# A change to a kernel

A Trainium2 kernel in Tile. Each change is traced through the code before it is run; then its result is given, and at the end why.

## The inputs

From the reference program:

~~~python
kernel_name = 'mk_adj_preln_d2_adj_512_87f22c'
def setup_inputs(seed: int = 0):
    np.random.seed(seed)
    _w = jnp.asarray
    def _rec_inputs():
        import jax
        import jax.numpy as jnp
        _gk = jax.random.key(seed)
        x = -0.0002928 + 1 * jax.random.normal(jax.random.fold_in(_gk, 1), (64, 256, 512), jnp.float32)
        _w = (1.0 + jnp.arange(256, dtype=jnp.float32)) ** -0.5
        _w = _w / _w.mean()
        _pij = jnp.clip(0.015625 * _w[:, None] * _w[None, :], 0.0, 1.0)
        _a = jax.random.uniform(jax.random.fold_in(_gk, 2), (64, 256, 256)) < _pij
        adj = _a
        return x, adj
    x, adj = _rec_inputs()
    def _L0_gnn_setup():
        import jax, jax.numpy as jnp
        import numpy as np
        QUERY_DIM = 512
        HEADS = 4
        DIM_HEAD = 64
        INNER = HEADS * DIM_HEAD
        B, N = (4, 2048)
        key = jax.random.key(seed)
        ks = jax.random.split(key, 6)
        s = 1.0 / np.sqrt(QUERY_DIM)
        x = jax.random.normal(ks[0], (B, N, QUERY_DIM), dtype=jnp.float32)
        adjacency_mask = jax.random.randint(ks[1], (B, N, N), 0, 2) > 0
        Wq = jax.random.normal(ks[2], (QUERY_DIM, INNER), dtype=jnp.float32) * s
        Wk = jax.random.normal(ks[3], (QUERY_DIM, INNER), dtype=jnp.float32) * s
        Wv = jax.random.normal(ks[4], (QUERY_DIM, INNER), dtype=jnp.float32) * s
        Wo = jax.random.normal(ks[5], (INNER, QUERY_DIM), dtype=jnp.float32) * (1.0 / np.sqrt(INNER))
        bo = jnp.zeros((QUERY_DIM,), dtype=jnp.float32)
        return {'x': x, 'adjacency_mask': adjacency_mask, 'Wq': Wq, 'Wk': Wk, 'Wv': Wv, 'Wo': Wo, 'bo': bo}
    _L0_gnn_all = _L0_gnn_setup()
    _L0_gnn_in = {k: v for k, v in _L0_gnn_all.items() if k in ('Wq', 'Wk', 'Wv', 'Wo', 'bo', )}
    del _L0_gnn_all
    def _L1_gnn_setup():
        import jax, jax.numpy as jnp
        import numpy as np
        EMB = 512
        HEADS = 8
        HEAD_DIM = 64
        INNER = HEADS * HEAD_DIM
        B, S = (2, 2048)
        SCALE = HEAD_DIM ** (-0.5)
        MIN_SCORE = -1000000000.0
        LN_EPS = 1e-05
        key = jax.random.key(seed)
        ks = jax.random.split(key, 6)
        x = jax.random.normal(ks[0], (B, S, EMB), dtype=jnp.float32)
        graph_mask = jax.random.uniform(ks[1], (B, S, S)) < 0.05
        gamma = jnp.ones((EMB,), jnp.float32)
        beta = jnp.zeros((EMB,), jnp.float32)
        w_qkv = jax.random.normal(ks[2], (3 * INNER, EMB), jnp.float32) * EMB ** (-0.5)
        w_out = jax.random.normal(ks[3], (EMB, INNER), jnp.float32) * INNER ** (-0.5)
        b_out = jnp.zeros((EMB,), jnp.float32)
        return {'x': x, 'graph_mask': graph_mask, 'gamma': gamma, 'beta': beta, 'w_qkv': w_qkv, 'w_out': w_out, 'b_out': b_out}
    _L1_gnn_all = _L1_gnn_setup()
    _L1_gnn_in = {k: v for k, v in _L1_gnn_all.items() if k in ('gamma', 'beta', 'w_qkv', 'w_out', 'b_out', )}
    del _L1_gnn_all
    return {
        "x": x,
        "adj": adj,
        "L0_gnn_Wq": _L0_gnn_in["Wq"],
        "L0_gnn_Wk": _L0_gnn_in["Wk"],
        "L0_gnn_Wv": _L0_gnn_in["Wv"],
        "L0_gnn_Wo": _L0_gnn_in["Wo"],
        "L0_gnn_bo": _L0_gnn_in["bo"],
        "L1_gnn_gamma": _L1_gnn_in["gamma"],
        "L1_gnn_beta": _L1_gnn_in["beta"],
        "L1_gnn_w_qkv": _L1_gnn_in["w_qkv"],
        "L1_gnn_w_out": _L1_gnn_in["w_out"],
        "L1_gnn_b_out": _L1_gnn_in["b_out"],
    }
~~~

## The kernel

This version passes the check below.

~~~python
from contextlib import ExitStack
import concourse.bass as bass
import concourse.tile as tile
from concourse import mybir
from concourse.masks import make_identity
from concourse._compat import with_exitstack
FP = mybir.dt.float32
U8 = mybir.dt.uint8
AF = mybir.ActivationFunctionType
ALU = mybir.AluOpType
EPS = 1e-5
BIG = 1e30
SMAX = 3e38
@with_exitstack
def kernel_body(
    ctx: ExitStack,
    tc: tile.TileContext,
    x: bass.AP,
    adj: bass.AP,
    wq: bass.AP,
    wk: bass.AP,
    wv: bass.AP,
    wo: bass.AP,
    bo: bass.AP,
    gamma: bass.AP,
    beta: bass.AP,
    w_qkv: bass.AP,
    w_out: bass.AP,
    b_out: bass.AP,
    out: bass.AP,
):
    nc = tc.nc
    P = 128
    B, N, D = x.shape
    DH = 64
    G = 2
    NSTEP = B // G
    NIC = N // P
    NT = G * NIC
    T = G * N
    NC = D // P
    I0 = wq.shape[1]
    I1 = w_out.shape[1]
    PR0, PR1 = I0 // P, I1 // P
    SCALE = DH ** -0.5
    const = ctx.enter_context(tc.tile_pool(name="const", bufs=1))
    io = ctx.enter_context(tc.tile_pool(name="io", bufs=2))
    act = ctx.enter_context(tc.tile_pool(name="act", bufs=1))
    sm = ctx.enter_context(tc.tile_pool(name="sm", bufs=3))
    stat = ctx.enter_context(tc.tile_pool(name="stat", bufs=4))
    ps_sc = ctx.enter_context(tc.tile_pool(name="ps_sc", bufs=3, space=bass.MemoryType.PSUM))
    ps_pt = ctx.enter_context(tc.tile_pool(name="ps_pt", bufs=2, space=bass.MemoryType.PSUM))
    ps_mm = ctx.enter_context(tc.tile_pool(name="ps_mm", bufs=3, space=bass.MemoryType.PSUM))
    ident = const.tile([P, P], FP, name="ident")
    make_identity(nc, ident)
    offdiag = const.tile([P, NIC, N], FP, name="offdiag")
    nc.gpsimd.memset(offdiag, 1.0)
    for t in range(NIC):
        nc.gpsimd.tensor_scalar(
            offdiag[:, t, t * P:(t + 1) * P], ident, -1.0, 1.0, op0=ALU.mult, op1=ALU.add
        )
    mhalf = const.tile([P, NT], FP, name="mhalf")
    nc.gpsimd.memset(mhalf, -0.5)
    loaded = {}
    def load(s):
        xt = io.tile([P, NT, D], FP, name="xt", bufs=3)
        nc.sync.dma_start(xt, x[s * G:(s + 1) * G].rearrange("g (t p) d -> p (g t) d", p=P))
        ad = io.tile([P, NT, N], U8, name="ad")
        nc.sync.dma_start(ad, adj[s * G:(s + 1) * G].rearrange("g (t p) j -> p (g t) j", p=P))
        loaded[s] = (xt, ad)
    load(0)
    wqkv0 = const.tile([P, NC, 3, I0], FP, name="wqkv0")
    for k, w in enumerate((wq, wk, wv)):
        nc.scalar.dma_start(wqkv0[:, :, k, :], w.rearrange("(c p) o -> p c o", p=P))
    wo0 = const.tile([P, PR0, D], FP, name="wo0")
    nc.scalar.dma_start(wo0, wo.rearrange("(c p) o -> p c o", p=P))
    def row(v, name):
        t = const.tile([P, D], FP, name=name)
        nc.scalar.dma_start(t, bass.AP(tensor=v.tensor, offset=v.offset, ap=[[0, P], [1, D]]))
        return t
    bo_b = row(bo, "bo_b")
    bout_b = row(b_out, "bout_b")
    gb = const.tile([P, 2, NC], FP, name="gb")
    wqkv1 = const.tile([P, NC, 3 * I1], FP, name="wqkv1")
    wo1 = const.tile([P, PR1, D], FP, name="wo1")
    def late_weights():
        gbr = const.tile([2 * NC, P], FP, name="gbr")
        nc.scalar.dma_start(gbr[:NC], gamma.rearrange("(c p) -> c p", p=P))
        nc.scalar.dma_start(gbr[NC:], beta.rearrange("(c p) -> c p", p=P))
        pg = ps_mm.tile([P, 2, NC], FP, name="mm")
        nc.tensor.transpose(pg.rearrange("p a c -> p (a c)"), gbr, ident[:2 * NC, :2 * NC])
        nc.vector.tensor_copy(gb, pg)
        for src, dst in ((w_qkv, wqkv1), (w_out, wo1)):
            rows, nin = src.shape[0] // P, src.shape[1] // P
            for r0 in range(0, rows, 4):
                wr = act.tile([P, 4, src.shape[1]], FP, name="wr", tag=("h1", "oT1")[r0 // 4 % 2])
                nc.scalar.dma_start(wr, src[r0 * P:(r0 + 4) * P].rearrange("(r p) i -> p r i", p=P))
                for c in range(nin):
                    pw = ps_mm.tile([P, 4 * P], FP, name="mm")
                    for r in range(4):
                        nc.tensor.transpose(
                            pw[:, r * P:(r + 1) * P], wr[:, r, c * P:(c + 1) * P], ident
                        )
                    nc.vector.tensor_copy(dst[:, c, r0 * P:(r0 + 4) * P], pw)
    def moments(src, name):
        mv = stat.tile([P, NT, 2], FP, name=name)
        for t in range(NT):
            bs = stat.tile([P, 6], FP, name="bs")
            nc.vector.bn_stats(bs, src[:, t, :])
            nc.vector.bn_aggr(mv[:, t, :], bs)
        return mv
    def rsqrt(var, name):
        r = stat.tile([P, NT], FP, name=name)
        nc.gpsimd.tensor_tensor(r, var, mhalf, ALU.pow)
        return r
    def center_scale(dst, src, mv, r):
        for t in range(NT):
            nc.vector.tensor_scalar(
                dst[:, t, :], src[:, t, :], mv[:, t, 0:1], r[:, t:t + 1],
                op0=ALU.subtract, op1=ALU.mult,
            )
    def transposed(h, name, evacuate):
        hT = act.tile([P, NC, T], FP, name=name)
        for c in range(NC):
            ph = ps_mm.tile([P, T], FP, name="mm")
            for t in range(NT):
                nc.tensor.transpose(ph[:, t * P:(t + 1) * P], h[:, t, c * P:(c + 1) * P], ident)
            evacuate(hT[:, c, :], ph, c)
        return hT
    def project(hT, w, inner, lyr):
        pairs = inner // P
        qT = act.tile([P, pairs, T], FP, name=f"qT{lyr}")
        kT = act.tile([P, pairs, T], FP, name=f"kT{lyr}")
        v = act.tile([P, NT, inner], FP, name=f"v{lyr}")
        for pr in range(pairs):
            for k, dst in ((0, qT), (1, kT)):
                pp = ps_mm.tile([P, T], FP, name="mm")
                for c in range(NC):
                    nc.tensor.matmul(
                        pp, w(c, k)[:, pr * P:(pr + 1) * P], hT[:, c, :],
                        start=(c == 0), stop=(c == NC - 1),
                    )
                nc.scalar.copy(dst[:, pr, :], pp)
        for t in range(NT):
            pv = ps_mm.tile([P, T], FP, name="mm")
            for c in range(NC):
                nc.tensor.matmul(
                    pv[:, :inner], hT[:, c, t * P:(t + 1) * P], w(c, 2),
                    start=(c == 0), stop=(c == NC - 1),
                )
            nc.scalar.copy(v[:, t, :], pv[:, :inner])
        return qT, kT, v
    def probs(qT, kT, neg, g, pr):
        sc = [ps_sc.tile([P, NIC, N], FP, name="sc") for _ in range(2)]
        for ic in range(NIC):
            for e in range(2):
                rows = slice(e * DH, (e + 1) * DH)
                i0 = g * N + ic * P
                nc.tensor.matmul(
                    sc[e][:, ic, :], qT[rows, pr, i0:i0 + P], kT[rows, pr, g * N:(g + 1) * N],
                    start=True, stop=True,
                )
        pm = sm.tile([P, 2, NIC, N], FP, name="pm")
        st = stat.tile([P, 3, 2, NIC], FP, name="st")
        for e in range(2):
            for ic in range(NIC):
                nc.vector.tensor_tensor_reduce(
                    out=pm[:, e, ic, :], in0=sc[e][:, ic, :], in1=neg[:, g * NIC + ic, :],
                    scale=-SCALE, scalar=SMAX, op0=ALU.add, op1=ALU.min,
                    accum_out=st[:, 0, e, ic:ic + 1],
                )
                nc.scalar.activation(
                    pm[:, e, ic, :], pm[:, e, ic, :], AF.Exp,
                    bias=st[:, 0, e, ic:ic + 1], scale=-1.0,
                    accum_out=st[:, 1, e, ic:ic + 1],
                )
            nc.vector.reciprocal(st[:, 2, e, :], st[:, 1, e, :])
            for ic in range(NIC):
                nc.vector.tensor_scalar(
                    pm[:, e, ic, :], pm[:, e, ic, :], st[:, 2, e, ic:ic + 1], None, op0=ALU.mult
                )
        return pm
    def weigh(pm, v, oT, g, pr):
        pT = sm.tile([P, 2, NIC, N], FP, name="pT")
        for e in range(2):
            pp = ps_pt.tile([P, NIC, N], FP, name="pt")
            for jc in range(NIC):
                for ic in range(NIC):
                    nc.tensor.transpose(
                        pp[:, jc, ic * P:(ic + 1) * P], pm[:, e, ic, jc * P:(jc + 1) * P], ident
                    )
            nc.vector.tensor_copy(pT[:, e], pp)
        po = ps_mm.tile([P, T], FP, name="mm")
        for jc in range(NIC):
            for e in range(2):
                c0 = pr * P + e * DH
                nc.tensor.matmul(
                    po[e * DH:(e + 1) * DH, :N], v[:, g * NIC + jc, c0:c0 + DH], pT[:, e, jc, :],
                    start=(jc == 0), stop=(jc == NIC - 1),
                )
        nc.scalar.copy(oT[:, pr, g * N:(g + 1) * N], po[:, :N])
    def attend(qkv, neg, pairs, lyr):
        qT, kT, v = qkv
        oT = act.tile([P, pairs, T], FP, name=f"oT{lyr}")
        units = [(g, pr) for g in range(G) for pr in range(pairs)]
        pending = []
        for u in units:
            pending.append((probs(qT, kT, neg, *u), u))
            if len(pending) > 2:
                pm, w = pending.pop(0)
                weigh(pm, v, oT, *w)
        for pm, w in pending:
            weigh(pm, v, oT, *w)
        return oT
    def combine(oT, w, pairs, res):
        for t in range(NT):
            po = ps_mm.tile([P, T], FP, name="mm")
            for pr in range(pairs):
                nc.tensor.matmul(
                    po[:, :D], oT[:, pr, t * P:(t + 1) * P], w[:, pr, :],
                    start=(pr == 0), stop=(pr == pairs - 1),
                )
            nc.vector.tensor_tensor(res[:, t, :], po[:, :D], res[:, t, :], ALU.add)
    def prepare(s):
        xt, ad = loaded.pop(s)
        n0 = io.tile([P, NT, N], FP, name="n0")
        nc.gpsimd.tensor_scalar(n0, ad, -1.0, BIG, op0=ALU.add, op1=ALU.mult)
        n1 = io.tile([P, NT, N], FP, name="n1")
        for g in range(G):
            nc.gpsimd.tensor_tensor(
                n1[:, g * NIC:(g + 1) * NIC, :], n0[:, g * NIC:(g + 1) * NIC, :], offdiag, ALU.mult
            )
        mv = moments(xt, "mv0")
        ve = stat.tile([P, NT], FP, name="ve0")
        nc.vector.tensor_scalar(ve, mv[:, :, 1], EPS, None, op0=ALU.add)
        h = act.tile([P, NT, D], FP, name="h0")
        center_scale(h, xt, mv, rsqrt(ve, "r0"))
        for t in range(NT):
            nc.gpsimd.tensor_tensor(xt[:, t, :], xt[:, t, :], bo_b, ALU.add)
        hT = transposed(
            h, "hT0", lambda d, p, c: nc.scalar.activation(d, p, AF.Relu)
        )
        qkv = project(hT, lambda c, k: wqkv0[:, c, k, :], I0, 0)
        return xt, n0, n1, qkv
    def layer1_front(x1):
        mv = moments(x1, "mv1")
        ge = act.tile([P, NT, D], FP, name="h1")
        for t in range(NT):
            nc.vector.tensor_scalar(
                ge[:, t, :], x1[:, t, :], mv[:, t, 0:1], 0.0, op0=ALU.subtract, op1=ALU.max
            )
        mg = moments(ge, "mg")
        ve = stat.tile([P, NT], FP, name="ve1")
        nc.vector.tensor_scalar(ve, mv[:, :, 1], EPS, EPS, op0=ALU.add, op1=ALU.mult)
        nc.vector.tensor_tensor(ve, ve, mg[:, :, 1], ALU.add)
        center_scale(ge, ge, mg, rsqrt(ve, "r1"))
        for t in range(NT):
            nc.gpsimd.tensor_tensor(x1[:, t, :], x1[:, t, :], bout_b, ALU.add)
        return ge
    def layer1_project(ge):
        hT = transposed(
            ge, "hT1",
            lambda d, p, c: nc.vector.tensor_scalar(
                d, p, gb[:, 0, c:c + 1], gb[:, 1, c:c + 1], op0=ALU.mult, op1=ALU.add
            ),
        )
        return project(hT, lambda c, k: wqkv1[:, c, k * I1:(k + 1) * I1], I1, 1)
    cur = prepare(0)
    late_weights()
    if NSTEP > 1:
        load(1)
    for s in range(NSTEP):
        xt, n0, n1, qkv0 = cur
        oT0 = attend(qkv0, n0, PR0, 0)
        combine(oT0, wo0, PR0, xt)
        ge = layer1_front(xt)
        if s + 1 < NSTEP:
            cur = prepare(s + 1)
            if s + 2 < NSTEP:
                load(s + 2)
        qkv1 = layer1_project(ge)
        oT1 = attend(qkv1, n1, PR1, 1)
        combine(oT1, wo1, PR1, xt)
        nc.sync.dma_start(out[s * G:(s + 1) * G].rearrange("g (t p) d -> p (g t) d", p=P), xt)
_INS = ['x', 'adj', 'L0_gnn_Wq', 'L0_gnn_Wk', 'L0_gnn_Wv', 'L0_gnn_Wo', 'L0_gnn_bo',
        'L1_gnn_gamma', 'L1_gnn_beta', 'L1_gnn_w_qkv', 'L1_gnn_w_out', 'L1_gnn_b_out']
_OUTS = [((64, 256, 512), 'float32')]
def kernel(**inputs):
    import numpy as _np
    import concourse.bacc as _bacc
    import concourse.tile as _tile
    from concourse import mybir as _mybir
    from concourse.bass_utils import run_bass_kernel_spmd as _run
    nc = _bacc.Bacc("TRN2", target_bir_lowering=False, num_devices=1)
    arrays, args = {}, []
    for name in _INS:
        a = _np.ascontiguousarray(inputs[name])
        arrays[f"in_{name}_dram"] = a
        args.append(nc.dram_tensor(f"in_{name}_dram", a.shape, _mybir.dt.from_np(a.dtype), kind="ExternalInput").ap())
    for i, (shape, dtype) in enumerate(_OUTS):
        dt = _mybir.dt.from_np(_np.dtype(dtype))
        args.append(nc.dram_tensor(f"out_{i}_dram", shape, dt, kind="ExternalOutput").ap())
    with _tile.TileContext(nc) as tc:
        kernel_body(tc, *args)
    r = _run(nc, [arrays], core_ids=[0])
    got = tuple(r.results[0][f"out_{i}_dram"] for i in range(len(_OUTS)))
    return got[0]
~~~

## The check

Each version is built for the chip and then run in the instruction-level simulator with its race detector on. The run must end, and the outputs must be finite and agree with the reference within bounds. A version can fail by a data race, a semaphore race, a deadlock, NaN or inf, wrong values, a read of memory that it has not written, or a refusal by the build. The simulator fills memory that was never written with NaN and refuses most reads of bytes that still belong to an earlier tile. Tile gives a tile its slot at its first write; tiles of one tag take their slots in the order in which the code first writes them, while other ready work may be reordered; a deadlock over slots is found when the kernel is built. The race detector takes semaphore waits and drains, with what follows from them, as order. Queue order serves between TensorE's matmuls and transposes, except in the row-tile case below; on another engine it does not order a compute instruction's write after an earlier compute instruction's read, whatever the distance. It also counts as data races, when nothing orders them, two engines on one PSUM bank and 32-partition quadrant, reads included; two matmuls from different row tiles of one tiling mode into one bank and quadrant; and two Pool instructions in which different Q7 cores both read or both write the same 16 partitions, the cores being counted from each operand's start partition. A wait on an engine's compute instruction covers its earlier compute instructions. Most reads of SBUF or PSUM bytes last written under another tensor's name are refused, padding included.

## Change 1, to the kernel above

~~~diff
--- before.py
+++ after.py
@@ -44,13 +44,14 @@
     PR0, PR1 = I0 // P, I1 // P
     SCALE = DH ** -0.5
     const = ctx.enter_context(tc.tile_pool(name="const", bufs=1))
-    io = ctx.enter_context(tc.tile_pool(name="io", bufs=2))
+    io = ctx.enter_context(tc.tile_pool(name="io", bufs=3))
     act = ctx.enter_context(tc.tile_pool(name="act", bufs=1))
     sm = ctx.enter_context(tc.tile_pool(name="sm", bufs=3))
     stat = ctx.enter_context(tc.tile_pool(name="stat", bufs=4))
     ps_sc = ctx.enter_context(tc.tile_pool(name="ps_sc", bufs=3, space=bass.MemoryType.PSUM))
     ps_pt = ctx.enter_context(tc.tile_pool(name="ps_pt", bufs=2, space=bass.MemoryType.PSUM))
     ps_mm = ctx.enter_context(tc.tile_pool(name="ps_mm", bufs=3, space=bass.MemoryType.PSUM))
+    ctx.enter_context(tc.manual_schedule())
     ident = const.tile([P, P], FP, name="ident")
     make_identity(nc, ident)
     offdiag = const.tile([P, NIC, N], FP, name="offdiag")
@@ -61,96 +62,164 @@
         )
     mhalf = const.tile([P, NT], FP, name="mhalf")
     nc.gpsimd.memset(mhalf, -0.5)
-    loaded = {}
-    def load(s):
-        xt = io.tile([P, NT, D], FP, name="xt", bufs=3)
-        nc.sync.dma_start(xt, x[s * G:(s + 1) * G].rearrange("g (t p) d -> p (g t) d", p=P))
-        ad = io.tile([P, NT, N], U8, name="ad")
-        nc.sync.dma_start(ad, adj[s * G:(s + 1) * G].rearrange("g (t p) j -> p (g t) j", p=P))
-        loaded[s] = (xt, ad)
-    load(0)
     wqkv0 = const.tile([P, NC, 3, I0], FP, name="wqkv0")
-    for k, w in enumerate((wq, wk, wv)):
-        nc.scalar.dma_start(wqkv0[:, :, k, :], w.rearrange("(c p) o -> p c o", p=P))
     wo0 = const.tile([P, PR0, D], FP, name="wo0")
-    nc.scalar.dma_start(wo0, wo.rearrange("(c p) o -> p c o", p=P))
-    def row(v, name):
-        t = const.tile([P, D], FP, name=name)
-        nc.scalar.dma_start(t, bass.AP(tensor=v.tensor, offset=v.offset, ap=[[0, P], [1, D]]))
-        return t
-    bo_b = row(bo, "bo_b")
-    bout_b = row(b_out, "bout_b")
+    bo_b = const.tile([P, D], FP, name="bo_b")
+    bout_b = const.tile([P, D], FP, name="bout_b")
     gb = const.tile([P, 2, NC], FP, name="gb")
     wqkv1 = const.tile([P, NC, 3 * I1], FP, name="wqkv1")
     wo1 = const.tile([P, PR1, D], FP, name="wo1")
-    def late_weights():
+    def first_weights():
+        for k, w in enumerate((wq, wk, wv)):
+            nc.scalar.dma_start(wqkv0[:, :, k, :], w.rearrange("(c p) o -> p c o", p=P))
+        nc.scalar.dma_start(wo0, wo.rearrange("(c p) o -> p c o", p=P))
+        for v, t in ((bo, bo_b), (b_out, bout_b)):
+            nc.scalar.dma_start(t, bass.AP(tensor=v.tensor, offset=v.offset, ap=[[0, P], [1, D]]))
+    def gamma_beta():
         gbr = const.tile([2 * NC, P], FP, name="gbr")
         nc.scalar.dma_start(gbr[:NC], gamma.rearrange("(c p) -> c p", p=P))
         nc.scalar.dma_start(gbr[NC:], beta.rearrange("(c p) -> c p", p=P))
         pg = ps_mm.tile([P, 2, NC], FP, name="mm")
         nc.tensor.transpose(pg.rearrange("p a c -> p (a c)"), gbr, ident[:2 * NC, :2 * NC])
         nc.vector.tensor_copy(gb, pg)
+    def weight_loads():
+        blocks = []
+        tags = ("h1", "hT1", "qT1", "kT1")
         for src, dst in ((w_qkv, wqkv1), (w_out, wo1)):
-            rows, nin = src.shape[0] // P, src.shape[1] // P
-            for r0 in range(0, rows, 4):
-                wr = act.tile([P, 4, src.shape[1]], FP, name="wr", tag=("h1", "oT1")[r0 // 4 % 2])
+            for r0 in range(0, src.shape[0] // P, 4):
+                wr = act.tile([P, 4, src.shape[1]], FP, name="wr", tag=tags[len(blocks)])
                 nc.scalar.dma_start(wr, src[r0 * P:(r0 + 4) * P].rearrange("(r p) i -> p r i", p=P))
-                for c in range(nin):
-                    pw = ps_mm.tile([P, 4 * P], FP, name="mm")
-                    for r in range(4):
-                        nc.tensor.transpose(
-                            pw[:, r * P:(r + 1) * P], wr[:, r, c * P:(c + 1) * P], ident
-                        )
-                    nc.vector.tensor_copy(dst[:, c, r0 * P:(r0 + 4) * P], pw)
-    def moments(src, name):
-        mv = stat.tile([P, NT, 2], FP, name=name)
-        for t in range(NT):
-            bs = stat.tile([P, 6], FP, name="bs")
-            nc.vector.bn_stats(bs, src[:, t, :])
-            nc.vector.bn_aggr(mv[:, t, :], bs)
-        return mv
+                blocks.append((wr, dst, r0))
+        return blocks
+    def weight_block(wr, dst, r0, c):
+        pw = ps_mm.tile([P, 4 * P], FP, name="mm")
+        for r in range(4):
+            nc.tensor.transpose(pw[:, r * P:(r + 1) * P], wr[:, r, c * P:(c + 1) * P], ident)
+        nc.vector.tensor_copy(dst[:, c, r0 * P:(r0 + 4) * P], pw)
+    S = [dict() for _ in range(NSTEP)]
+    def load(s):
+        xt = io.tile([P, NT, D], FP, name="xt", bufs=4)
+        nc.sync.dma_start(xt, x[s * G:(s + 1) * G].rearrange("g (t p) d -> p (g t) d", p=P))
+        ad = io.tile([P, NT, N], U8, name="ad")
+        nc.sync.dma_start(ad, adj[s * G:(s + 1) * G].rearrange("g (t p) j -> p (g t) j", p=P))
+        S[s].update(xt=xt, ad=ad)
+    def mask0(s):
+        n0 = act.tile([P, NT, N], FP, name="n0")
+        nc.gpsimd.tensor_scalar(n0, S[s]["ad"], -1.0, BIG, op0=ALU.add, op1=ALU.mult)
+        S[s]["n0"] = n0
+    def mask1(s):
+        n1 = act.tile([P, NT, N], FP, name="n1")
+        nc.gpsimd.tensor_scalar(n1, S[s]["ad"], -1.0, BIG, op0=ALU.add, op1=ALU.mult)
+        for g in range(G):
+            v = n1[:, g * NIC:(g + 1) * NIC, :]
+            nc.gpsimd.tensor_tensor(v, v, offdiag, ALU.mult)
+        S[s]["n1"] = n1
+    def moments(mv, src, t):
+        bs = stat.tile([P, 6], FP, name="bs")
+        nc.vector.bn_stats(bs, src[:, t, :])
+        nc.vector.bn_aggr(mv[:, t, :], bs)
     def rsqrt(var, name):
-        r = stat.tile([P, NT], FP, name=name)
+        r = stat.tile([P, NT], FP, name=name, bufs=2)
         nc.gpsimd.tensor_tensor(r, var, mhalf, ALU.pow)
         return r
-    def center_scale(dst, src, mv, r):
+    def norm0_stats(s):
+        mv = stat.tile([P, NT, 2], FP, name="mv0", bufs=2)
+        for t in range(NT):
+            moments(mv, S[s]["xt"], t)
+        ve = stat.tile([P, NT], FP, name="ve0", bufs=2)
+        nc.vector.tensor_scalar(ve, mv[:, :, 1], EPS, None, op0=ALU.add)
+        S[s].update(mv=mv, r=rsqrt(ve, "r0"))
+    def norm0_apply(s):
+        xt, mv, r = S[s]["xt"], S[s]["mv"], S[s]["r"]
+        h = act.tile([P, NT, D], FP, name="h0")
         for t in range(NT):
             nc.vector.tensor_scalar(
-                dst[:, t, :], src[:, t, :], mv[:, t, 0:1], r[:, t:t + 1],
+                h[:, t, :], xt[:, t, :], mv[:, t, 0:1], r[:, t:t + 1],
                 op0=ALU.subtract, op1=ALU.mult,
             )
-    def transposed(h, name, evacuate):
-        hT = act.tile([P, NC, T], FP, name=name)
+        for t in range(NT):
+            nc.gpsimd.tensor_tensor(xt[:, t, :], xt[:, t, :], bo_b, ALU.add)
+        S[s]["h"] = h
+    def norm1_stats(s, t):
+        st, x1 = S[s], S[s]["xt"]
+        if t == 0:
+            st["mv"] = stat.tile([P, NT, 2], FP, name="mv1", bufs=2)
+            st["mg"] = stat.tile([P, NT, 2], FP, name="mg", bufs=2)
+            st["h"] = act.tile([P, NT, D], FP, name="h1")
+        moments(st["mv"], x1, t)
+        nc.vector.tensor_scalar(
+            st["h"][:, t, :], x1[:, t, :], st["mv"][:, t, 0:1], 0.0,
+            op0=ALU.subtract, op1=ALU.max,
+        )
+        moments(st["mg"], st["h"], t)
+        nc.gpsimd.tensor_tensor(x1[:, t, :], x1[:, t, :], bout_b, ALU.add)
+        if t == NT - 1:
+            ve = stat.tile([P, NT], FP, name="ve1", bufs=2)
+            nc.vector.tensor_scalar(ve, st["mv"][:, :, 1], EPS, EPS, op0=ALU.add, op1=ALU.mult)
+            nc.vector.tensor_tensor(ve, ve, st["mg"][:, :, 1], ALU.add)
+            st["r"] = rsqrt(ve, "r1")
+    def norm1_apply(s):
+        st = S[s]
+        for t in range(NT):
+            nc.vector.tensor_scalar(
+                st["h"][:, t, :], st["h"][:, t, :], st["mg"][:, t, 0:1], st["r"][:, t:t + 1],
+                op0=ALU.subtract, op1=ALU.mult,
+            )
+    def transpose_h(s, lyr, c):
+        st = S[s]
+        if c == 0:
+            st["hT"] = act.tile([P, NC, T], FP, name=f"hT{lyr}")
+        ph = ps_mm.tile([P, T], FP, name="mm")
+        for t in range(NT):
+            nc.tensor.transpose(ph[:, t * P:(t + 1) * P], st["h"][:, t, c * P:(c + 1) * P], ident)
+        if lyr == 0:
+            nc.scalar.activation(st["hT"][:, c, :], ph, AF.Relu)
+        else:
+            nc.vector.tensor_scalar(
+                st["hT"][:, c, :], ph, gb[:, 0, c:c + 1], gb[:, 1, c:c + 1],
+                op0=ALU.mult, op1=ALU.add,
+            )
+    def weight(lyr, c, k):
+        return wqkv0[:, c, k, :] if lyr == 0 else wqkv1[:, c, k * I1:(k + 1) * I1]
+    def project_qk(s, lyr, pr, k):
+        st, pairs = S[s], (PR0, PR1)[lyr]
+        key = f"{'qk'[k]}T{lyr}"
+        if pr == 0:
+            st[key] = act.tile([P, pairs, T], FP, name=key)
+        pp = ps_mm.tile([P, T], FP, name="mm")
         for c in range(NC):
-            ph = ps_mm.tile([P, T], FP, name="mm")
-            for t in range(NT):
-                nc.tensor.transpose(ph[:, t * P:(t + 1) * P], h[:, t, c * P:(c + 1) * P], ident)
-            evacuate(hT[:, c, :], ph, c)
-        return hT
-    def project(hT, w, inner, lyr):
-        pairs = inner // P
-        qT = act.tile([P, pairs, T], FP, name=f"qT{lyr}")
-        kT = act.tile([P, pairs, T], FP, name=f"kT{lyr}")
-        v = act.tile([P, NT, inner], FP, name=f"v{lyr}")
+            nc.tensor.matmul(
+                pp, weight(lyr, c, k)[:, pr * P:(pr + 1) * P], st["hT"][:, c, :],
+                start=(c == 0), stop=(c == NC - 1),
+            )
+        nc.scalar.copy(st[key][:, pr, :], pp)
+    def project_v(s, lyr, t):
+        st, inner = S[s], (I0, I1)[lyr]
+        if t == 0:
+            st[f"v{lyr}"] = act.tile([P, NT, inner], FP, name=f"v{lyr}")
+        pv = ps_mm.tile([P, T], FP, name="mm")
+        for c in range(NC):
+            nc.tensor.matmul(
+                pv[:, :inner], st["hT"][:, c, t * P:(t + 1) * P], weight(lyr, c, 2),
+                start=(c == 0), stop=(c == NC - 1),
+            )
+        nc.scalar.copy(st[f"v{lyr}"][:, t, :], pv[:, :inner])
+    def combine(s, lyr, t):
+        st, pairs, w = S[s], (PR0, PR1)[lyr], (wo0, wo1)[lyr]
+        po = ps_mm.tile([P, T], FP, name="mm")
         for pr in range(pairs):
-            for k, dst in ((0, qT), (1, kT)):
-                pp = ps_mm.tile([P, T], FP, name="mm")
-                for c in range(NC):
-                    nc.tensor.matmul(
-                        pp, w(c, k)[:, pr * P:(pr + 1) * P], hT[:, c, :],
-                        start=(c == 0), stop=(c == NC - 1),
-                    )
-                nc.scalar.copy(dst[:, pr, :], pp)
-        for t in range(NT):
-            pv = ps_mm.tile([P, T], FP, name="mm")
-            for c in range(NC):
-                nc.tensor.matmul(
-                    pv[:, :inner], hT[:, c, t * P:(t + 1) * P], w(c, 2),
-                    start=(c == 0), stop=(c == NC - 1),
-                )
-            nc.scalar.copy(v[:, t, :], pv[:, :inner])
-        return qT, kT, v
-    def probs(qT, kT, neg, g, pr):
+            nc.tensor.matmul(
+                po[:, :D], st[f"oT{lyr}"][:, pr, t * P:(t + 1) * P], w[:, pr, :],
+                start=(pr == 0), stop=(pr == pairs - 1),
+            )
+        nc.vector.tensor_tensor(st["xt"][:, t, :], po[:, :D], st["xt"][:, t, :], ALU.add)
+    def store(s):
+        nc.sync.dma_start(
+            out[s * G:(s + 1) * G].rearrange("g (t p) d -> p (g t) d", p=P), S[s]["xt"]
+        )
+    def scores(s, lyr, g, pr):
+        st = S[s]
+        qT, kT, neg = st[f"qT{lyr}"], st[f"kT{lyr}"], st[f"n{lyr}"]
         sc = [ps_sc.tile([P, NIC, N], FP, name="sc") for _ in range(2)]
         for ic in range(NIC):
             for e in range(2):
@@ -161,27 +230,31 @@
                     start=True, stop=True,
                 )
         pm = sm.tile([P, 2, NIC, N], FP, name="pm")
-        st = stat.tile([P, 3, 2, NIC], FP, name="st")
+        sa = stat.tile([P, 3, 2, NIC], FP, name="sa")
         for e in range(2):
             for ic in range(NIC):
                 nc.vector.tensor_tensor_reduce(
                     out=pm[:, e, ic, :], in0=sc[e][:, ic, :], in1=neg[:, g * NIC + ic, :],
                     scale=-SCALE, scalar=SMAX, op0=ALU.add, op1=ALU.min,
-                    accum_out=st[:, 0, e, ic:ic + 1],
+                    accum_out=sa[:, 0, e, ic:ic + 1],
                 )
                 nc.scalar.activation(
                     pm[:, e, ic, :], pm[:, e, ic, :], AF.Exp,
-                    bias=st[:, 0, e, ic:ic + 1], scale=-1.0,
-                    accum_out=st[:, 1, e, ic:ic + 1],
-                )
-            nc.vector.reciprocal(st[:, 2, e, :], st[:, 1, e, :])
+                    bias=sa[:, 0, e, ic:ic + 1], scale=-1.0,
+                    accum_out=sa[:, 1, e, ic:ic + 1],
+                )
+        st["pm", lyr, g, pr] = pm, sa
+    def normalise(s, lyr, g, pr):
+        pm, sa = S[s]["pm", lyr, g, pr]
+        nc.vector.reciprocal(sa[:, 2], sa[:, 1])
+        for e in range(2):
             for ic in range(NIC):
                 nc.vector.tensor_scalar(
-                    pm[:, e, ic, :], pm[:, e, ic, :], st[:, 2, e, ic:ic + 1], None, op0=ALU.mult
-                )
-        return pm
-    def weigh(pm, v, oT, g, pr):
-        pT = sm.tile([P, 2, NIC, N], FP, name="pT")
+                    pm[:, e, ic, :], pm[:, e, ic, :], sa[:, 2, e, ic:ic + 1], None, op0=ALU.mult
+                )
+    def turn(s, lyr, g, pr):
+        pm, _ = S[s].pop(("pm", lyr, g, pr))
+        pT = sm.tile([P, 2, NIC, N], FP, name="pT", bufs=2)
         for e in range(2):
             pp = ps_pt.tile([P, NIC, N], FP, name="pt")
             for jc in range(NIC):
@@ -189,99 +262,96 @@
                     nc.tensor.transpose(
                         pp[:, jc, ic * P:(ic + 1) * P], pm[:, e, ic, jc * P:(jc + 1) * P], ident
                     )
-            nc.vector.tensor_copy(pT[:, e], pp)
+            if e == 0:
+                nc.vector.tensor_copy(pT[:, e], pp)
+            else:
+                nc.scalar.copy(pT[:, e], pp)
+        S[s]["pT", lyr, g, pr] = pT
+    def weigh(s, lyr, g, pr):
+        st, pT = S[s], S[s].pop(("pT", lyr, g, pr))
+        if f"oT{lyr}" not in st:
+            st[f"oT{lyr}"] = act.tile([P, (PR0, PR1)[lyr], T], FP, name=f"oT{lyr}")
         po = ps_mm.tile([P, T], FP, name="mm")
         for jc in range(NIC):
             for e in range(2):
                 c0 = pr * P + e * DH
                 nc.tensor.matmul(
-                    po[e * DH:(e + 1) * DH, :N], v[:, g * NIC + jc, c0:c0 + DH], pT[:, e, jc, :],
-                    start=(jc == 0), stop=(jc == NIC - 1),
-                )
-        nc.scalar.copy(oT[:, pr, g * N:(g + 1) * N], po[:, :N])
-    def attend(qkv, neg, pairs, lyr):
-        qT, kT, v = qkv
-        oT = act.tile([P, pairs, T], FP, name=f"oT{lyr}")
-        units = [(g, pr) for g in range(G) for pr in range(pairs)]
-        pending = []
-        for u in units:
-            pending.append((probs(qT, kT, neg, *u), u))
-            if len(pending) > 2:
-                pm, w = pending.pop(0)
-                weigh(pm, v, oT, *w)
-        for pm, w in pending:
-            weigh(pm, v, oT, *w)
-        return oT
-    def combine(oT, w, pairs, res):
-        for t in range(NT):
-            po = ps_mm.tile([P, T], FP, name="mm")
-            for pr in range(pairs):
-                nc.tensor.matmul(
-                    po[:, :D], oT[:, pr, t * P:(t + 1) * P], w[:, pr, :],
-                    start=(pr == 0), stop=(pr == pairs - 1),
-                )
-            nc.vector.tensor_tensor(res[:, t, :], po[:, :D], res[:, t, :], ALU.add)
-    def prepare(s):
-        xt, ad = loaded.pop(s)
-        n0 = io.tile([P, NT, N], FP, name="n0")
-        nc.gpsimd.tensor_scalar(n0, ad, -1.0, BIG, op0=ALU.add, op1=ALU.mult)
-        n1 = io.tile([P, NT, N], FP, name="n1")
-        for g in range(G):
-            nc.gpsimd.tensor_tensor(
-                n1[:, g * NIC:(g + 1) * NIC, :], n0[:, g * NIC:(g + 1) * NIC, :], offdiag, ALU.mult
-            )
-        mv = moments(xt, "mv0")
-        ve = stat.tile([P, NT], FP, name="ve0")
-        nc.vector.tensor_scalar(ve, mv[:, :, 1], EPS, None, op0=ALU.add)
-        h = act.tile([P, NT, D], FP, name="h0")
-        center_scale(h, xt, mv, rsqrt(ve, "r0"))
-        for t in range(NT):
-            nc.gpsimd.tensor_tensor(xt[:, t, :], xt[:, t, :], bo_b, ALU.add)
-        hT = transposed(
-            h, "hT0", lambda d, p, c: nc.scalar.activation(d, p, AF.Relu)
-        )
-        qkv = project(hT, lambda c, k: wqkv0[:, c, k, :], I0, 0)
-        return xt, n0, n1, qkv
-    def layer1_front(x1):
-        mv = moments(x1, "mv1")
-        ge = act.tile([P, NT, D], FP, name="h1")
-        for t in range(NT):
-            nc.vector.tensor_scalar(
-                ge[:, t, :], x1[:, t, :], mv[:, t, 0:1], 0.0, op0=ALU.subtract, op1=ALU.max
-            )
-        mg = moments(ge, "mg")
-        ve = stat.tile([P, NT], FP, name="ve1")
-        nc.vector.tensor_scalar(ve, mv[:, :, 1], EPS, EPS, op0=ALU.add, op1=ALU.mult)
-        nc.vector.tensor_tensor(ve, ve, mg[:, :, 1], ALU.add)
-        center_scale(ge, ge, mg, rsqrt(ve, "r1"))
-        for t in range(NT):
-            nc.gpsimd.tensor_tensor(x1[:, t, :], x1[:, t, :], bout_b, ALU.add)
-        return ge
-    def layer1_project(ge):
-        hT = transposed(
-            ge, "hT1",
-            lambda d, p, c: nc.vector.tensor_scalar(
-                d, p, gb[:, 0, c:c + 1], gb[:, 1, c:c + 1], op0=ALU.mult, op1=ALU.add
-            ),
-        )
-        return project(hT, lambda c, k: wqkv1[:, c, k * I1:(k + 1) * I1], I1, 1)
-    cur = prepare(0)
-    late_weights()
-    if NSTEP > 1:
-        load(1)
+                    po[e * DH:(e + 1) * DH, :N], st[f"v{lyr}"][:, g * NIC + jc, c0:c0 + DH],
+                    pT[:, e, jc, :], start=(jc == 0), stop=(jc == NIC - 1),
+                )
+        nc.scalar.copy(st[f"oT{lyr}"][:, pr, g * N:(g + 1) * N], po[:, :N])
+    PERIOD = 86.0
+    events = []
+    def at(period, place, fn, *args):
+        events.append((period * PERIOD + place, len(events), fn, args))
+    GROUP, HALF, TURN = 3.4, 1.7, 0.43
+    SLOT = PERIOD / 12
     for s in range(NSTEP):
-        xt, n0, n1, qkv0 = cur
-        oT0 = attend(qkv0, n0, PR0, 0)
-        combine(oT0, wo0, PR0, xt)
-        ge = layer1_front(xt)
-        if s + 1 < NSTEP:
-            cur = prepare(s + 1)
-            if s + 2 < NSTEP:
-                load(s + 2)
-        qkv1 = layer1_project(ge)
-        oT1 = attend(qkv1, n1, PR1, 1)
-        combine(oT1, wo1, PR1, xt)
-        nc.sync.dma_start(out[s * G:(s + 1) * G].rearrange("g (t p) d -> p (g t) d", p=P), xt)
+        at(s - 3, 20.0, load, s)
+        p = s - 2
+        at(p, 40.0, norm0_stats, s)
+        at(p, 50.0, norm0_apply, s)
+        at(p, 58.0, mask0, s)
+        place = 63.5
+        for c in range(NC):
+            at(p, place, transpose_h, s, 0, c)
+            place += TURN
+        for pr in range(PR0):
+            for k in range(2):
+                at(p, place, project_qk, s, 0, pr, k)
+                place += GROUP
+        for t in range(NT):
+            at(p, place, project_v, s, 0, t)
+            place += HALF
+        p = s - 1
+        units = [(g, pr) for g in range(G) for pr in range(PR0)]
+        for i, (g, pr) in enumerate(units):
+            u = i * SLOT + 0.2
+            at(p, u, scores, s, 0, g, pr)
+            at(p, u + 2.0, normalise, s, 0, g, pr)
+            at(p, u + 4.5, turn, s, 0, g, pr)
+            at(p, u + SLOT + 1.5, weigh, s, 0, g, pr)
+        for t in range(NT):
+            at(p, 43.0 + t * HALF, combine, s, 0, t)
+            at(p, 43.5 + t * HALF, norm1_stats, s, t)
+        at(p, 60.0, norm1_apply, s)
+        p = s
+        place = 0.0
+        for c in range(NC):
+            at(p, place, transpose_h, s, 1, c)
+            place += TURN
+        for k in range(2):
+            at(p, place, project_qk, s, 1, 0, k)
+            place += GROUP
+        at(p, 12.0, mask1, s)
+        place = 22.2
+        for t in range(NT):
+            at(p, place, project_v, s, 1, t)
+            place += GROUP
+        for pr in range(1, PR1):
+            if pr == 2:
+                place += 4 * HALF
+            for k in range(2):
+                at(p, place, project_qk, s, 1, pr, k)
+                place += GROUP
+        units = [(0, 0), (1, 0), (0, 1), (1, 1), (0, 2), (0, 3), (1, 2), (1, 3)]
+        for i, (g, pr) in enumerate(units):
+            u = (4 + i) * SLOT + 0.2
+            at(p, u, scores, s, 1, g, pr)
+            at(p, u + 2.0, normalise, s, 1, g, pr)
+            at(p, u + 4.5, turn, s, 1, g, pr)
+            at(p, u + SLOT + 1.5, weigh, s, 1, g, pr)
+        for t in range(NT):
+            at(p + 1, 8.5 + t * GROUP, combine, s, 1, t)
+        at(p + 1, 22.3, store, s)
+    at(-3, 21.0, first_weights)
+    blocks = []
+    at(-2, 10.0, lambda: blocks.extend(weight_loads()))
+    at(-1, 20.0, gamma_beta)
+    for i in range(16):
+        at(-1, 22.0 + 0.5 * i, lambda i=i: weight_block(*blocks[i // 4], i % 4))
+    for _, _, fn, args in sorted(events, key=lambda e: e[:2]):
+        fn(*args)
 _INS = ['x', 'adj', 'L0_gnn_Wq', 'L0_gnn_Wk', 'L0_gnn_Wv', 'L0_gnn_Wo', 'L0_gnn_bo',
         'L1_gnn_gamma', 'L1_gnn_beta', 'L1_gnn_w_qkv', 'L1_gnn_w_out', 'L1_gnn_b_out']
 _OUTS = [((64, 256, 512), 'float32')]
~~~

### Trace

1. The diff, in order.
   - `io` goes from 2 to 3 bufs, and `tc.manual_schedule()` is entered.
   - Constant tiles are declared first. Their DMAs move into `first_weights`, `gamma_beta` and `weight_loads` (tags h1, hT1, qT1, kT1).
   - `load` gives `xt` four bufs and `ad` three. `n0` and `n1` move to `act` (one buf each), and `n1` is now computed from `ad` and masked in place.
   - Norm, transpose, projection, combine and store become small functions keyed by `S[s]`. The stat tags get bufs=2.
   - `probs` splits into `scores` and `normalise`. `weigh` splits into `turn` and `weigh`, with pT at 2 bufs and one evacuation on the scalar engine.
   - The driver becomes a list of events sorted by `period * 86 + place`.

2. Is there SBUF space? Per partition:
   - const: 512+2048+16+12288+4096+2048+2048+32+24576+8192+512 = 56368.
   - io: 4*8192 + 3*1024 = 35840.
   - act: n0, n1, qT0, kT0, v0 and oT0 at 4096 each = 24576; h0, h1, hT0, hT1, qT1, kT1, v1 and oT1 at 8192 each = 65536; together 90112.
   - sm: 3*4096 + 2*4096 = 20480.
   - The sum is 202800, plus about 1 KiB of stats. The Trainium skill, page "SBUF — State Buffer", leaves about 208 KiB = 212992, so it fits. PSUM is 3+2+3 = 8 banks.

3. Weights. `first_weights` is at -3*86+21. `weight_loads` is at -2*86+10 and makes four blocks (three of w_qkv, one of w_out), each [P,4,512] = 8192 bytes, matching its tag. The sixteen `weight_block` calls run at -86+22 to -86+29.5. h1 of step 0 is first written at -86+43.5, and hT1, qT1 and kT1 at 0 or later. `gamma_beta` at -86+20 precedes its reader at 0. All are written before use.

4. Layer 0 of step s. Stats are at (s-2, 40), h0 at 50, n0 at 58, transposes at 63.5 to 64.79, q/k at 65.22 to 75.42, and v at 78.82 to 83.92. Scores follow at (s-1, 0.2), 7.37, 14.53 and 21.7. The last weigh is at 30.37, and combine at 43 to 48.1. Does n0 get overwritten too early? n0 of step s is written at (s-2, 58), and the scores reading step s-1's n0 end at (s-2, 21.7). It closes. qT0, kT0, v0 and oT0 close by the same numbers.

5. Layer 1 of step s. Transposes are at (s, 0) to 1.29, q/k pair 0 at 1.72 and 5.12, and v at 22.2, 25.6, 29.0 and 32.4. Pair 1 is at 35.8 and 39.2, pair 2 at 49.4 and 52.8, and pair 3 at 56.2 and 59.6. Scores start at 28.87; pair 1 first appears at 43.2, pair 2 at 57.53 and pair 3 at 64.7. Every operand precedes its reader. The last weigh is at 87.7, so (s+1, 1.7). v1 is next written at (s+1, 22.2), oT1 is combined at (s+1, 8.5) to 18.7, and its successor is written at (s+1, 37.53). These single-buffered tags close.

6. pm, pT and sc. Units are 7.17 apart; turn is at u+4.5 and weigh at u+8.67. The next turn is at u+11.67, so two pT slots suffice and pm needs one at a time. The three sc slots are filled two per unit, and each unit's reductions are written before the next unit's matmuls. No cycle appears.

7. `ad` has three slots. `load(s)` is at (s-3, 20) and replaces step s-3's tile, whose last reader `mask1` is at (s-3, 12). The reader comes first, so this tag is sound.

8. `xt` has four slots. `load(s)` replaces step s-4's tile. Does that tile finish before (s-3, 20)? Its last accessor is `at(p + 1, 22.3, store, s)`. For step s-4 that gives period s-3, place 22.3.
   - First trips: loads 0, 1, 2 and 3 are at -238, -152, -66 and 20, filling slots 0 to 3.
   - Load 4 is at 86+20 = 106. `store(0)` is at 86+22.3 = 108.3. The combines of step 0 are at 94.5, 97.9, 101.3 and 104.7, so only the store is outstanding.
   - Middle: load 16 is at 13*86+20 = 1138, and store 12 at 1140.3. Last: load 31 is at 2428, and store 27 at 2430.3. The inversion holds for every load from 4 on.

9. Can something else break that inversion? Both are `nc.sync.dma_start`. The first write to xt(4) needs the release of xt(0), and the release depends on every accessor, including the DMA in `store` that reads it. With the earlier scheduler, the store could be taken while the load waited for a slot. `tc.manual_schedule()` by its name gives up that reordering and keeps the traced order, which is the purpose of the sorted event list; its definition is not printed. In traced order the load sits ahead of the store on one queue. The Trainium skill, page "DMA: Bandwidth & Descriptors", says a DMA's semaphore wait happens on the issuing sequencer before dispatch, so a waiting load holds back the store behind it.

10. Could it instead be a race or stale data? That would need the load to write without waiting, and Tile makes slot reuse wait for the release. The load therefore waits for a store queued behind it, which is a cycle.

11. Remaining places. `normalise` takes the reciprocal over `sa[:, 1]`, four values all written by the activations in `scores`. `n1` in place on Pool uses identical partitions for both operands, so each Q7 core keeps to its own. The scalar copy of pt reads PSUM, which is legal. Layers 0 and 1 overwrite `S[s]["h"]` and `["mv"]` only after the earlier use.

12. Weighing. Arithmetic, space and the other tags hold. The one fault is that four xt buffers are one short for a load placed 2.3 before the store it depends on. It is met at load 4 on every manually ordered schedule and would appear as a slot deadlock while building. The remaining doubt is whether the manual mode still lets the store pass the load.

Verdict before the run: it deadlocks (chance of passing: 10 in 100).

### Result

The version deadlocked.

~~~text
DeadlockException: Deadlock detected!
Tile xt_1592 (needed by I-1593, InstDMACopy from kernel.py::102) is waiting for a slot of tag 'xt' (without tag= or offset=, a tile's tag is its name) of pool 'io' (bufs=4); all of that tag's slots are held by xt_117, xt_340, xt_814, xt_99.
If the tiles on a line above must be live at the same time, raise bufs= for their tag or give some of them another tag.
  line 373, in kernel: with _tile.TileContext(nc) as tc:
~~~

## Trying a fix

Steps 8 and 9 found this. xt_1592, needed by the DMA I-1593, is load 4's tile; xt_99, xt_117, xt_340 and xt_814 fill bufs=4. The place 20.0 in `at(s - 3, 20.0, load, s)` must exceed 22.3; a fifth buffer would spend 8192 bytes of scarce space.

~~~diff
--- before.py
+++ after.py
@@ -288,5 +288,5 @@
     SLOT = PERIOD / 12
     for s in range(NSTEP):
-        at(s - 3, 20.0, load, s)
+        at(s - 3, 24.0, load, s)
         p = s - 2
         at(p, 40.0, norm0_stats, s)
~~~

Load 4 now falls at 110, after store 0 at 108.3, and every later pair keeps that 1.7 margin. The load stays ahead of `norm0_stats` at (s-2, 40), and `ad` is still released at (s-3, 12). Space is unchanged. Recounted places for the other single-buffered tags also close. The remaining risk is a race or a wrong value that the build failure hid, which the recount makes small. Chance of passing: 88 in 100.

The patched version passed the check.

The run confirms that a store placed ahead of the load frees the `xt` slot in time; the patched version was not run on a chip. The place need not exceed 22.3: at a tie the sort goes by the event's index, and `store` of step s-4 is appended before `load` of step s. The patch cures the fault for the check. It gives up 4.0 of the load's lead over `norm0_stats` and puts load 0 behind `first_weights`. By the code, `store` could instead move between the last combine at 18.7 and the load at 20.0; that was not run.

## Why change 1 failed

The rule, from the message and the code, is that, where the written order is kept as it is here, every access of a slot's old tile that is on the same engine's queue as the first write that reuses the slot has to stand ahead of that write. A DMA that only reads the tile, such as the one in `store`, counts among the accesses that the release waits for.

The kernel before the change had three `xt` slots and wrote `load(s + 2)` after the previous step's store, so the slot's last reader already stood ahead of the load.

On a chip. The build stops while the instructions are being ordered, so no program exists and nothing reaches a chip.

The trace in hindsight. The forecast was right, and step 8 decided it. Its recount holds for the later loads too.

Step 1 overstates in "The stat tags get bufs=2": `bs` and `sa` are made without `bufs=` and keep the pool's four; nothing later rests on it.

Step 9 rested on the name `manual_schedule`, whose definition is not printed; the result bears out that the load does not let the later store pass. The patched version settles the space sum and the other tags for the check.

To carry over. When a kernel's order becomes a hand-made timetable under `manual_schedule`, compare for each tag the place of the first write of tile s with the place of the last access of tile s minus `bufs`, stores included.
